# Prologue reordering: second-attention weight residuals and RMS statistics moved inside the first projection stage

A Trainium2 kernel in raw Bass, reviewed for correctness before it was run.

## The reference

~~~python
import numpy as np
import jax
import jax.numpy as jnp
def _softmax(x, axis=-1):
    return jax.nn.softmax(x, axis=axis)
def _gelu(x):
    return jax.nn.gelu(x, approximate=True)
def _silu(x):
    return jax.nn.silu(x)
def _sigmoid(x):
    return jax.nn.sigmoid(x)
def _layernorm(x, axis=-1, eps=1e-05):
    m = jnp.mean(x, axis=axis, keepdims=True)
    v = jnp.var(x, axis=axis, keepdims=True)
    return (x - m) / jnp.sqrt(v + eps)
def _scatter_add(tgt, idx, src, axis=0):
    return tgt.at[idx].add(src)
def _segment_sum(src, seg, n):
    return jax.ops.segment_sum(src, seg, n)
kernel_name = 'mk_recurrent_d1_jaxref_r8_9f6400'
def setup_inputs(seed: int=0):
    np.random.seed(seed)
    _w = jnp.asarray
    def _L0_attn_setup():
        import jax, jax.numpy as jnp
        import numpy as np
        E = 256
        H = 16
        HD = E // H
        CKV = 64
        CQ = 192
        RD = 64
        SCALE = 1.0 / np.sqrt(HD + RD)
        def _rope(qr, kr, offset=0):
            s = qr.shape[2]
            t = jnp.arange(offset, offset + s, dtype=jnp.float32)
            inv_freq = 1.0 / 10000.0 ** (jnp.arange(0, RD, 2, dtype=jnp.float32) / RD)
            freqs = t[:, None] * inv_freq[None, :]
            cos = jnp.concatenate([jnp.cos(freqs)] * 2, axis=-1)
            sin = jnp.concatenate([jnp.sin(freqs)] * 2, axis=-1)
            def rot(x):
                x1, x2 = (x[..., :RD // 2], x[..., RD // 2:])
                return jnp.concatenate([-x2, x1], axis=-1)
            return (qr * cos + rot(qr) * sin, kr * cos + rot(kr) * sin)
        key = jax.random.key(seed)
        ks = jax.random.split(key, 10)
        def w(k, out_d, in_d):
            return jax.random.normal(k, (out_d, in_d), jnp.float32) * (1.0 / np.sqrt(in_d))
        return {'x': jax.random.normal(ks[0], (2, 256, E), jnp.float32), 'w_dq': w(ks[1], CQ, E), 'w_uq': w(ks[2], H * HD, CQ), 'w_dkv': w(ks[3], CKV, E), 'w_uk': w(ks[4], H * HD, CKV), 'w_uv': w(ks[5], H * HD, CKV), 'w_qr': w(ks[6], H * RD, CQ), 'w_kr': w(ks[7], H * RD, E), 'w_out': w(ks[8], E, E)}
    _L0_attn_in = _L0_attn_setup()
    def _L0_ffn_setup():
        import jax, jax.numpy as jnp
        import numpy as np
        B, S, HID = (2, 256, 256)
        NUM_HEADS = 16
        HEAD_DIM = HID // NUM_HEADS
        NUM_EXPERTS = 8
        TOP_K = 2
        INTER = 512
        EPS = 1e-05
        def _rmsnorm(x, w, eps=EPS):
            return x * jax.lax.rsqrt(jnp.mean(x * x, axis=-1, keepdims=True) + eps) * w
        def _moe(x_flat, Wr, Wg, Wu, Wd):
            T = x_flat.shape[0]
            logits = x_flat @ Wr.T
            top_logits, top_idx = jax.lax.top_k(logits, TOP_K)
            probs = jax.nn.softmax(top_logits, axis=-1)
            cw = jnp.zeros((T, NUM_EXPERTS), x_flat.dtype)
            cw = cw.at[jnp.arange(T)[:, None], top_idx].add(probs)
            hg = jnp.einsum('eih,th->eti', Wg, x_flat)
            hu = jnp.einsum('eih,th->eti', Wu, x_flat)
            y = jnp.einsum('ehi,eti->eth', Wd, jax.nn.silu(hg) * hu)
            return jnp.einsum('eth,te->th', y, cw)
        key = jax.random.key(seed)
        ks = jax.random.split(key, 12)
        sd_h = 1.0 / np.sqrt(HID)
        sd_i = 1.0 / np.sqrt(INTER)
        return {'x': jax.random.normal(ks[0], (B, S, HID), jnp.float32), 'Wq': jax.random.normal(ks[1], (HID, HID), jnp.float32) * sd_h, 'Wk': jax.random.normal(ks[2], (HID, HID), jnp.float32) * sd_h, 'Wv': jax.random.normal(ks[3], (HID, HID), jnp.float32) * sd_h, 'Wo': jax.random.normal(ks[4], (HID, HID), jnp.float32) * sd_h, 'w_ln1': jnp.ones((HID,), jnp.float32), 'w_ln2': jnp.ones((HID,), jnp.float32), 'Wr': jax.random.normal(ks[5], (NUM_EXPERTS, HID), jnp.float32) * sd_h, 'Wg': jax.random.normal(ks[6], (NUM_EXPERTS, INTER, HID), jnp.float32) * sd_h, 'Wu': jax.random.normal(ks[7], (NUM_EXPERTS, INTER, HID), jnp.float32) * sd_h, 'Wd': jax.random.normal(ks[8], (NUM_EXPERTS, HID, INTER), jnp.float32) * sd_i}
    _L0_ffn_in = _L0_ffn_setup()
    _d = {'L0_attn_x': _L0_attn_in['x'], 'L0_attn_w_dq': _L0_attn_in['w_dq'], 'L0_attn_w_uq': _L0_attn_in['w_uq'], 'L0_attn_w_dkv': _L0_attn_in['w_dkv'], 'L0_attn_w_uk': _L0_attn_in['w_uk'], 'L0_attn_w_uv': _L0_attn_in['w_uv'], 'L0_attn_w_qr': _L0_attn_in['w_qr'], 'L0_attn_w_kr': _L0_attn_in['w_kr'], 'L0_attn_w_out': _L0_attn_in['w_out'], 'L0_ffn_Wq': _L0_ffn_in['Wq'], 'L0_ffn_Wk': _L0_ffn_in['Wk'], 'L0_ffn_Wv': _L0_ffn_in['Wv'], 'L0_ffn_Wo': _L0_ffn_in['Wo'], 'L0_ffn_w_ln1': _L0_ffn_in['w_ln1'], 'L0_ffn_w_ln2': _L0_ffn_in['w_ln2'], 'L0_ffn_Wr': _L0_ffn_in['Wr'], 'L0_ffn_Wg': _L0_ffn_in['Wg'], 'L0_ffn_Wu': _L0_ffn_in['Wu'], 'L0_ffn_Wd': _L0_ffn_in['Wd']}
    _x0 = _d['L0_attn_x']
    _d['L0_attn_x'] = jax.random.normal(jax.random.fold_in(jax.random.key(seed), 1), (8, 256, 256), dtype=_x0.dtype)
    del _x0
    return _d
def reference(L0_attn_x, L0_attn_w_dq, L0_attn_w_uq, L0_attn_w_dkv, L0_attn_w_uk, L0_attn_w_uv, L0_attn_w_qr, L0_attn_w_kr, L0_attn_w_out, L0_ffn_Wq, L0_ffn_Wk, L0_ffn_Wv, L0_ffn_Wo, L0_ffn_w_ln1, L0_ffn_w_ln2, L0_ffn_Wr, L0_ffn_Wg, L0_ffn_Wu, L0_ffn_Wd):
    def _L0_attn_ref(x, w_dq, w_uq, w_dkv, w_uk, w_uv, w_qr, w_kr, w_out):
        import jax, jax.numpy as jnp
        import numpy as np
        E = 256
        H = 16
        HD = E // H
        CKV = 64
        CQ = 192
        RD = 64
        SCALE = 1.0 / np.sqrt(HD + RD)
        def _rope(qr, kr, offset=0):
            s = qr.shape[2]
            t = jnp.arange(offset, offset + s, dtype=jnp.float32)
            inv_freq = 1.0 / 10000.0 ** (jnp.arange(0, RD, 2, dtype=jnp.float32) / RD)
            freqs = t[:, None] * inv_freq[None, :]
            cos = jnp.concatenate([jnp.cos(freqs)] * 2, axis=-1)
            sin = jnp.concatenate([jnp.sin(freqs)] * 2, axis=-1)
            def rot(x):
                x1, x2 = (x[..., :RD // 2], x[..., RD // 2:])
                return jnp.concatenate([-x2, x1], axis=-1)
            return (qr * cos + rot(qr) * sin, kr * cos + rot(kr) * sin)
        b, s, _ = x.shape
        c_q = x @ w_dq.T
        q_c = (c_q @ w_uq.T).reshape(b, s, H, HD).transpose(0, 2, 1, 3)
        c_kv = x @ w_dkv.T
        k_c = (c_kv @ w_uk.T).reshape(b, s, H, HD).transpose(0, 2, 1, 3)
        v = (c_kv @ w_uv.T).reshape(b, s, H, HD).transpose(0, 2, 1, 3)
        q_r = (c_q @ w_qr.T).reshape(b, s, H, RD).transpose(0, 2, 1, 3)
        k_r = (x @ w_kr.T).reshape(b, s, H, RD).transpose(0, 2, 1, 3)
        q_r, k_r = _rope(q_r, k_r, offset=0)
        q = jnp.concatenate([q_c, q_r], axis=-1)
        k = jnp.concatenate([k_c, k_r], axis=-1)
        attn = jnp.einsum('bhqd,bhkd->bhqk', q, k) * SCALE
        mask = jnp.triu(jnp.full((s, s), -jnp.inf, jnp.float32), k=1)
        attn = jax.nn.softmax((attn + mask).astype(jnp.float32), axis=-1).astype(q.dtype)
        out = jnp.einsum('bhqk,bhkd->bhqd', attn, v)
        out = out.transpose(0, 2, 1, 3).reshape(b, s, H * HD)
        return out @ w_out.T
    def _L0_ffn_ref(x, Wq, Wk, Wv, Wo, w_ln1, w_ln2, Wr, Wg, Wu, Wd):
        import jax, jax.numpy as jnp
        import numpy as np
        B, S, HID = (2, 256, 256)
        NUM_HEADS = 16
        HEAD_DIM = HID // NUM_HEADS
        NUM_EXPERTS = 8
        TOP_K = 2
        INTER = 512
        EPS = 1e-05
        def _rmsnorm(x, w, eps=EPS):
            return x * jax.lax.rsqrt(jnp.mean(x * x, axis=-1, keepdims=True) + eps) * w
        def _moe(x_flat, Wr, Wg, Wu, Wd):
            T = x_flat.shape[0]
            logits = x_flat @ Wr.T
            top_logits, top_idx = jax.lax.top_k(logits, TOP_K)
            probs = jax.nn.softmax(top_logits, axis=-1)
            cw = jnp.zeros((T, NUM_EXPERTS), x_flat.dtype)
            cw = cw.at[jnp.arange(T)[:, None], top_idx].add(probs)
            hg = jnp.einsum('eih,th->eti', Wg, x_flat)
            hu = jnp.einsum('eih,th->eti', Wu, x_flat)
            y = jnp.einsum('ehi,eti->eth', Wd, jax.nn.silu(hg) * hu)
            return jnp.einsum('eth,te->th', y, cw)
        b, s, hid = x.shape
        residual = x
        xn = _rmsnorm(x, w_ln1)
        q = (xn @ Wq.T).reshape(b, s, NUM_HEADS, HEAD_DIM)
        k = (xn @ Wk.T).reshape(b, s, NUM_HEADS, HEAD_DIM)
        v = (xn @ Wv.T).reshape(b, s, NUM_HEADS, HEAD_DIM)
        scale = 1.0 / np.sqrt(HEAD_DIM)
        attn = jnp.einsum('bqhd,bkhd->bhqk', q, k) * scale
        causal = jnp.tril(jnp.ones((s, s), bool))
        attn = jnp.where(causal[None, None], attn, -jnp.inf)
        attn = jax.nn.softmax(attn, axis=-1)
        h = jnp.einsum('bhqk,bkhd->bqhd', attn, v).reshape(b, s, hid)
        x = residual + h @ Wo.T
        residual = x
        xn = _rmsnorm(x, w_ln2)
        moe_out = _moe(xn.reshape(-1, hid), Wr, Wg, Wu, Wd).reshape(b, s, hid)
        return residual + moe_out
    x = L0_attn_x
    xn = _layernorm(x, axis=-1)
    s = _L0_attn_ref(xn, L0_attn_w_dq, L0_attn_w_uq, L0_attn_w_dkv, L0_attn_w_uk, L0_attn_w_uv, L0_attn_w_qr, L0_attn_w_kr, L0_attn_w_out)
    g = _silu(_L0_ffn_ref(xn, L0_ffn_Wq, L0_ffn_Wk, L0_ffn_Wv, L0_ffn_Wo, L0_ffn_w_ln1, L0_ffn_w_ln2, L0_ffn_Wr, L0_ffn_Wg, L0_ffn_Wu, L0_ffn_Wd))
    x = x + s * g
    return x
_drawn_inputs = setup_inputs
def setup_inputs(seed=0):
    import zlib
    import numpy as np
    out = dict(_drawn_inputs(seed))
    spreads = {'L0_ffn_w_ln1': (1.0, 0.2), 'L0_ffn_w_ln2': (1.0, 0.2)}
    factors = {}
    for name, (base, spread) in spreads.items():
        noise = np.random.default_rng([zlib.crc32(name.encode()), seed]).standard_normal(out[name].shape)
        drawn = base * np.exp(spread * noise) if base else spread * noise
        out[name] = jnp.asarray(drawn.astype(out[name].dtype))
    for name, factor in factors.items():
        out[name] = (out[name] * factor).astype(out[name].dtype)
    return out
~~~

## The kernel before

This version passed the check below.

Parts that the change does not touch are left out, as marked.

~~~python
from contextlib import ExitStack
import numpy as np
import concourse.bass as bass
from concourse import mybir
F32 = mybir.dt.float32
F32R = mybir.dt.float32r
BF16 = mybir.dt.bfloat16
U32 = mybir.dt.uint32
ALU = mybir.AluOpType
ACT = mybir.ActivationFunctionType
AX = mybir.AxisListType
P = 128
B, S, E = 8, 256, 256
H, D, RD = 16, 16, 64
CQ, CKV = 192, 64
RT = CQ // 2
NE, FF = 8, 512
T = B * S
TT = T // P
ET = E // P
HW = RD + D
MROW = HW
G = 4
NG = H // G
PADV = 32
ST = 64
MROW2 = 3 * D
V1 = D
QC, KC, VC = 0, H * HW, 2 * H * HW
Q2C = VC + H * D
V2C = Q2C + 2 * H * D
WC = V2C + H * D
CH = G * HW
EPS = 1e-5
BIG = -1e30
BOUND = 1e30
IT = FF // P
TC = 512
NC = T // TC
WG, WU, WD = 0, ET * FF, 2 * ET * FF
WE = WD + IT * E
# ... lines 42 to 44 left out
def build(nc, x, w_cols, w_dq, w_uqr, w_dkv, w_ukv, w_out, w_o, w_ln1, w_ln2, w_r, w_experts,
          cosines, sines, ident, mask, mask_t, seen_t, experts_iota, out):
    ctx = ExitStack()
    with ctx:
        def sb(name, shape, dt=F32, stack=ctx):
            return stack.enter_context(nc.sbuf_tensor(name, shape, dt))
        def sem(name):
            return ctx.enter_context(nc.semaphore(name))
        xn = sb("xn", [P, TT, E])
        s_dram = nc.dram_tensor("mla_branch", (T, E), F32).ap()
# ... lines 55 to 135 left out
        ps = [ctx.enter_context(nc.psum_tensor(f"ps{i}", [P, 512], F32)) for i in range(8)]
# ... lines 137 to 150 left out
        st_b = sem("stats_joined")
        powd = sem("rstd_ready")
        xnd = sem("xn_ready")
        msd = sem("mean_squares")
        rmd = sem("rms1_ready")
        xbd = sem("batch_copied")
        rbd = sem("rms1_copied")
# ... lines 158 to 242 left out
        N_DIRECT = 1 + ET
        N_COMB = ET * (NG + 1)
        EARLY = TT - 2
        LOADED = (slice(0, 2), slice(2, TT // 2), slice(TT // 2, TT))
        ROUTED = (slice(0, EARLY), slice(EARLY, TT))
        def normalised(t):
            return nc.vector.tensor_scalar(xn[:, t, :], xn[:, t, :], mv[:, t, 0:1], rstd[:, t:t + 1],
                                           ALU.subtract, ALU.mult)
        def bank2(u):
            return ps[(3, 2, 0)[u % 3]]
        def rope_part(w, m):
            return w[:, m, KC:VC].rearrange("p (h c) -> p h c", h=H)[:, :, 0:RD]
        block = ctx.enter_context(nc.Block())
        @block.sync
        def _(sp):
# ... lines 258 to 261 left out
            for t, loaded in zip(LOADED, s_x):
                sp.dma_start(xn[:, t, :], x.rearrange("(t p) e -> p t e", p=P)[:, t, :]).then_inc(loaded, 16)
            for dst, src in ((w_cols_raw[:, :, :], w_cols.rearrange("(m p) n -> p m n", p=P)),
                             (ln1[:, :], w_ln1)):
                sp.dma_start(dst, src).then_inc(s_w, 16)
            for dst, src in ((ln2[:, :], w_ln2),
# ... lines 268 to 301 left out
                for s in range(2):
                    sp.wait_ge(weld, 2 * i + s + 1)
                    sp.dma_start(raw[:, s, :],
                                 w_experts[bass.ds(2 * i + s + 2, 1), :, :].rearrange("o p n -> (o p) n")
                                 ).then_inc(rawd[s], 16)
            o_v = out.rearrange("(t p) e -> p t e", p=P)
            pieces = [slice(4 * j, 4 * j + 4) for j in range(NC - 1)] + [slice(TT - 4, TT - 2), slice(TT - 2, TT)]
            for j, t in enumerate(pieces):
                sp.wait_ge(fin, j + 1)
                sp.dma_start(o_v[:, t, :], xr[:, t, :]).then_inc(s_out, 16)
            sp.wait_ge(s_out, 16 * len(pieces))
        @block.gpsimd
        def _(pool):
            nc.gpsimd.memset(mhalf[:, :], -0.5)
            nc.gpsimd.memset(tok[:, :, :, RD:P], 0.0)
            nc.gpsimd.memset(v1[:, :, :, :], 0.0)
            nc.gpsimd.memset(v2[:, :, :, :], 0.0)
            nc.gpsimd.memset(ks[:, :, :, :].bitcast(F32), 0.0)
            nc.gpsimd.memset(qs[:, :, :, :].bitcast(F32), 0.0).then_inc(clear, 1)
            pool.wait_ge(clear, 1)
            nc.gpsimd.memset(v1[:, :, :, V1:V1 + 1], 1.0)
            nc.gpsimd.memset(v2[:, :, :, V1:V1 + 1], 1.0)
            nc.gpsimd.memset(tok[:, 1:4:2, :, MROW:MROW + 1], 1.0)
            nc.gpsimd.memset(ks[:, :, :, MROW2:MROW2 + 1].bitcast(F32), 1.0)
            nc.gpsimd.memset(qt2[:, :, :].bitcast(F32), 0.0).then_inc(clear, 1)
            def power(k, t):
                pool.wait_ge(st_b, t.stop + k + 1)
                nc.gpsimd.tensor_tensor(rstd[:, t], msq[:, t], mhalf[:, t], ALU.pow).then_inc(powd, 1)
            power(0, slice(0, 2))
            pool.wait_ge(wfh, 1)
            nc.gpsimd.tensor_tensor(rope_part(wl, 0), w_cols_raw[:, 0, 0:H * RD].rearrange("p (h c) -> p h c", h=H),
                                    rope_part(wh, 0).bitcast(F32), ALU.subtract).then_inc(wdonep, 1)
            power(1, slice(2, TT))
            pool.wait_ge(msd, 3)
            nc.gpsimd.tensor_tensor(rms1[:, :], msq[:, :], mhalf[:, :], ALU.pow).then_inc(rmd, 1)
            def rope_sums(b):
                for n in range(2 * 2 * NG):
                    wait(pool, roped, 16 * b + n + 1)
                    t = tok[:, n % 4, :, 0:RD]
                    nc.gpsimd.tensor_tensor(t, t, swp[:, n % 2, :, :], ALU.add).then_inc(tokd, 1)
            rope_sums(0)
            with pool.Fori(1, B) as b:
                rope_sums(b)
            for k, t in enumerate(ROUTED):
                pool.wait_ge(ms2, 2 * k + 2)
                nc.gpsimd.tensor_tensor(rstd[:, t], msq[:, t], mhalf[:, t], ALU.pow).then_inc(rm2, 1)
        def order(step_proj, step_tr, after):
            for i in range(2 * 9 + 2):
                if i < 18:
                    step_proj(i)
                if i >= 2 and (i - 2) % 9 != 8:
                    step_tr(i - 2, 8 * ((i - 2) // 9) + (i - 2) % 9)
                after.get(i, lambda: None)()
        @block.tensor
        def _(pe):
            def mm(o, a, m, start, stop, **k):
                return nc.tensor.matmul(o, a, m, start=start, stop=stop, skip_group_check=True, **k)
            def proj(o, c0, n, tt):
                t = slice(tt * P, (tt + 1) * P)
                k = 0
                for a, m in ((xth, wh), (xth, wl), (xtl, wh)):
                    for e in range(ET):
                        i = mm(o, a[:, e, t], m[:, e, c0:c0 + n], k == 0, k == 2 * 3 - 1)
                        k += 1
                return i
            def max_t(b, negm, mx, mtr):
                wait(pe, mx, 16 * b + H)
                for t in range(2):
                    i = nc.tensor.transpose(ps[2][0:H, t * P:(t + 1) * P], negm[:, t, :], idf[:, :])
                i.then_inc(mtr, 1)
            def project_heads(b, ov_, fa, on_, fb, of_, wo, od):
                def to_tokens():
                    wait(pe, ov_, NG * b + NG)
                    for tt in range(2):
                        for g in range(NG):
# ... lines 377 to 398 left out
            def transpose_x(b):
# ... lines 400 to 405 left out
                i.then_inc(tr0, 1)
            def stage_p1(b, after):
                wait(pe, v2d, b)
                wait(pe, xtld, b + 1)
                def step_proj(i):
                    tt, c = i // 9, i % 9
                    if i >= 2:
                        j = i - 2
                        if j % 9 == 8:
                            wait(pe, v1d, 2 * b + j // 9 + 1)
                        else:
                            wait(pe, roped, 16 * b + 8 * (j // 9) + j % 9 + 1)
                    if c < 8:
                        c0 = (QC, KC)[c % 2] + (c // 2) * CH
                        proj(ps[i % 2][:, 0:CH], c0, CH, tt).then_inc(p1d, 1)
                    else:
                        proj(ps[i % 2][:, 0:H * D], VC, H * D, tt).then_inc(p1d, 1)
                def step_tr(i, n):
# ... lines 424 to 433 left out
            def project_qk2(b, tt):
                if tt == 0:
                    wait(pe, roped, 16 * b + 16)
                else:
                    wait(pe, s2d, 4 * b + 2)
                proj(ps[0][:, :], Q2C, 2 * H * D, tt).then_inc(p2d, 1)
            def project_v2(b):
                wait(pe, v1d, 2 * b + 2)
                proj(ps[1][:, 0:H * D], V2C, H * D, 0)
                proj(ps[1][:, H * D:2 * H * D], V2C, H * D, 1).then_inc(p2d, 1)
            def stage_p2(b, after):
                max_t(b, negm1, mx1, mtr1)
                for u in range(8):
# ... lines 447 to 458 left out
                    i.then_inc(tr2, 1)
                    after.get(u, lambda: None)()
            def raw_scores(o, q, k):
                for t in range(2):
# ... lines 463 to 487 left out
            def heads(b, scores_t, st, ex_, exm, pv, ov_, v, before_h0, before_pv0, max_head, after):
# ... lines 489 to 501 left out
                for h in range(H):
# ... lines 503 to 507 left out
                    if h >= G and h % G == G - 1:
                        values(h // G - 1)
                    after.get(h, lambda: None)()
                max_head(H - 1)
                return lambda: values(NG - 1)
# ... lines 513 to 603 left out
            pe.wait_ge(combl, N_COMB)
            pe.wait_ge(wdone, 1)
            pe.wait_ge(wdonep, 1)
            stage_p1(0, {17: lambda: project_qk2(0, 0)})
# ... lines 608 to 639 left out
            def expert(e, s, first, final):
                def chunk(c, nxt, after):
                    for it in range(1, IT):
                        gate_up(e, s, c, it)
                        down(e, s, c, it - 1)
                        after.get(it, lambda: None)()
                    nxt()
                    down(e, s, c, IT - 1)
                if first:
# ... lines 649 to 655 left out
                    pe.wait_ge(x2ld, TT)
                with pe.Fori(1 if first else 0, NC - 1) as c:
                    chunk(c, lambda: gate_up(e, s, c + 1, 0), {})
                chunk(NC - 1, (lambda: None) if final else (lambda: gate_up(e + 1, 1 - s, 0, 0)), {})
            for step in close2(last):
                step()
# ... lines 662 to 672 left out
        def _(act):
# ... lines 674 to 678 left out
            def products_high(m):
                for c in range(NG + 1):
# ... lines 681 to 683 left out
                    if c < NG:
                        copy(wh[:, m, QC + c * CH:QC + (c + 1) * CH], o[:, 0:CH]).then_inc(combh, 1)
                    else:
                        copy(wh[:, m, KC:VC].rearrange("p (h c) -> p h c", h=H)[:, :, RD:HW],
                             o[:, 0:H * D].rearrange("p (h c) -> p h c", h=H))
                        copy(wh[:, m, VC:VC + H * D], o[:, H * D:2 * H * D]).then_inc(combh, 1)
            def x_high(b):
                wait(act, tr0, b + 1)
# ... lines 692 to 696 left out
            for m in range(ET):
                copy(rope_part(wh, m), w_cols_raw[:, m, 0:H * RD].rearrange("p (h c) -> p h c", h=H)).then_inc(wfh, 1)
            products_high(1)
            for m in range(ET):
                nc.scalar.activation(wh[:, m, Q2C:WC], w_cols_raw[:, m, H * RD:], ACT.Copy,
                                     scale=ln1[:, m:m + 1]).then_inc(wfh, 1)
            act.wait_ge(s_k, 16 * 6)
            copy(idb[:, :], idf[:, :]).then_inc(cast, 1)
# ... lines 705 to 713 left out
            def keep_back(b, fb, of_, od):
                wait(act, fb, b + 1)
                copy(otf[:, :, :].rearrange("p e t -> p (e t)"), ps[6][:, :]).then_inc(of_, 1)
            def rounded(b, g):
                wait(act, qke, 16 * b + 10 + 2 * (g // 2))
                wait(act, m1d, 16 * b + 2 * max(g - 1, 0))
                copy(kr[:, g % 2, :, :], kt[:, 2 * g:2 * g + 2, :]).then_inc(rkd, 1)
            def stage_p1(b, after):
                if not isinstance(b, int) or b > 0:
                    max_t2(b - 1)
# ... lines 724 to 735 left out
                order(step_proj, step_tr, after)
            def qk2_high(b, tt):
                wait(act, rbd, b + 1)
                wait(act, p2d, 3 * b + 1 + 2 * tt)
# ... lines 740 to 751 left out
            def stage_p2(b, after):
                max_t1(b)
                wait(act, st2, 16 * b)
                for u in range(8):
# ... lines 756 to 758 left out
                    if u % 2 == 0:
                        h0 = 8 * (u // 2 % 2)
                        copy(qt2[0:ST, h0:h0 + 8:2, t], a[0:ST, :, :]).then_inc(t2e, 1)
                    else:
                        copy(kt2[:, 4 * (u // 2 % 2):4 * (u // 2 % 2) + 4, t], a).then_inc(t2e, 1)
                    after.get(u, lambda: None)()
            def exps(b, st, ex_, pv, ov_, pv_before, fa_before, scale, after):
                pv_before()
# ... lines 767 to 771 left out
                for h in range(H):
# ... lines 773 to 778 left out
                    if h in (9, 13):
                        keep((h - 9) // G)
                    after.get(h, lambda: None)()
                keep(2)
                keep(3)
            act.wait_ge(clear, 2)
            def batch(b, first, more):
# ... lines 786 to 791 left out
                exps(b, st1, ex1, pv1, ov1, lambda: wait(act, pv2, NG * b), lambda: wait(act, fa2, b),
                     float(HW) ** -0.5, after)
                if more:
                    stage_p1(b + 1, {4: lambda: keep_back(b, fb1, of1, o1), 14: lambda: rounded(b + 1, 0),
                                     16: lambda: rounded(b + 1, 1)})
                    after = {h: lambda h=h: rounded(b + 1, h // 2 + 1) for h in range(2, H - 2, 2)}
                    after[1] = lambda: qk2_high(b + 1, 0)
                    after[11] = lambda: qk2_high(b + 1, 1)
                else:
                    max_t2(b)
                    after = {h: lambda h=h: scaled(h + 1) for h in range(EARLY - 1)}
                    def scaled3():
                        scaled(3)
                        keep_back(b, fb1, of1, o1)
                    after[2] = scaled3
                    scaled(0)
                exps(b, st2, ex2, pv2, ov2, lambda: wait(act, pv1, NG * b + NG), lambda: wait(act, fa1, b + 1),
                     float(D) ** -0.5, after)
                if not more:
                    keep_back(b, fb2, of2, o2)
            def scaled(t):
                wait(act, tr3, t + 1)
                wait(act, lgd, t - 1)
                wait(act, x2ld, t - 1)
                o = ps[t % 4] if t < EARLY else ps[6 + t % 2]
                for e in range(ET):
                    a = nc.scalar.activation(yt[:, t % 2, e, :], o[:, e * P:(e + 1) * P], ACT.Copy,
                                             scale=ln2[:, e:e + 1])
                a.then_inc(ytd, 1)
            act.wait_ge(wdonep, 1)
            act.wait_ge(cast, 2)
            act.wait_ge(wdone, N_DIRECT)
            stage_p1(0, {14: lambda: rounded(0, 0), 16: lambda: rounded(0, 1)})
            qk2_high(0, 0)
            for g in range(2, H // 2):
                rounded(0, g)
                if g == 6:
                    qk2_high(0, 1)
            batch(0, True, True)
            with act.Fori(1, last) as b:
                batch(b, False, True)
            batch(last, False, False)
            def silu(n, it):
                wait(act, gd, 4 * n + it + 1)
                wait(act, hfd, 4 * n + it - 1)
                nc.scalar.activation(sg[:, it % 2, :], ps[it % 2][:, :], ACT.Silu).then_inc(sgd, 1)
            def silus(n):
                for it in range(IT):
                    silu(n, it)
            for it in range(3):
                silu(0, it)
            for t in range(EARLY, TT):
                scaled(t)
            silu(0, 3)
            act.wait_ge(gch, 1)
            nc.scalar.activation(gate[:, 1, :], gate[:, 0, :], ACT.Exp).then_inc(gex, 1)
            silus(1)
            with act.Fori(2, NE * NC - NC + 1) as n:
                silus(n)
            def ffn_silu(j):
                act.wait_ge(yd, NE * NC - NC + j + 1)
                wait(act, mud, j)
                if j < NC - 1:
                    nc.scalar.activation(gl[:, :, :], xn[:, 4 * j:4 * j + 4, :], ACT.Silu).then_inc(gld, 1)
                else:
                    for k in range(2):
                        nc.scalar.activation(gl[:, 2 * k:2 * k + 2, :], xn[:, 4 * j + 2 * k:4 * j + 2 * k + 2, :],
                                             ACT.Silu).then_inc(gld, 1)
            for c in range(1, NC):
                for it in range(IT):
# ... lines 862 to 866 left out
        def _(dve):
            def copy(o, a):
                return nc.vector.tensor_copy(o, a)
            def minus(o, a, b):
                return nc.vector.tensor_tensor(o, a, b.bitcast(F32), ALU.subtract)
            def norm_stats(t):
                for i in range(t.start, t.stop):
                    nc.vector.bn_stats(stats[:, i, :], xn[:, i, :]).then_inc(st_a, 1)
            def variances(t, n):
                dve.wait_ge(st_a, t.stop)
                for i in range(t.start, t.stop):
                    nc.vector.bn_aggr(mv[:, i, :], stats[:, i, :]).then_inc(st_b, 1)
                dve.wait_ge(st_b, t.stop + n)
                nc.vector.tensor_scalar(msq[:, t], mv[:, t, 1], EPS, None, ALU.add).then_inc(st_b, 1)
            dve.wait_ge(s_x[0], 16)
            norm_stats(LOADED[0])
# ... lines 883 to 885 left out
            def products_low(m):
                for c in range(NG + 1):
                    w = (NG + 1) * m + c
                    dve.wait_ge(combh, w + 1)
                    o = ps[1 + w % 7]
                    if c < NG:
                        cs = slice(QC + c * CH, QC + (c + 1) * CH)
                        minus(wl[:, m, cs], o[:, 0:CH], wh[:, m, cs]).then_inc(combl, 1)
                    else:
                        kh, kl = (a[:, m, KC:VC].rearrange("p (h c) -> p h c", h=H)[:, :, RD:HW] for a in (wh, wl))
                        minus(kl, o[:, 0:H * D].rearrange("p (h c) -> p h c", h=H), kh)
                        cs = slice(VC, VC + H * D)
                        minus(wl[:, m, cs], o[:, H * D:2 * H * D], wh[:, m, cs]).then_inc(combl, 1)
            def copy_batch(b):
                wait(dve, tr0, b)
                copy(xb[:, :, :], xn[:, bass.ds(2 * b, 2), :]).then_inc(xbd, 1)
            def x_low(b):
                wait(dve, xthd, b + 1)
                minus(xtl[:, :, :].rearrange("p e t -> p (e t)"), ps[0][:, :],
                      xth[:, :, :].rearrange("p e t -> p (e t)")).then_inc(xtld, 1)
            dve.wait_ge(powd, 1)
            for t in range(2):
                normalised(t).then_inc(xnd, 1)
            dve.wait_ge(xnd, 2)
            copy_batch(0)
            products_low(0)
            x_low(0)
            dve.wait_ge(s_x[2], 16)
            norm_stats(LOADED[2])
            products_low(1)
            dve.wait_ge(wfh, 2)
            minus(rope_part(wl, 1), w_cols_raw[:, 1, 0:H * RD].rearrange("p (h c) -> p h c", h=H),
                  rope_part(wh, 1)).then_inc(wdone, 1)
            variances(slice(2, TT), 1)
            def mha_weights_low():
                for m in range(ET):
                    dve.wait_ge(wfh, ET + m + 1)
                    nc.vector.scalar_tensor_tensor(out=wl[:, m, Q2C:WC], in0=w_cols_raw[:, m, H * RD:],
                                                   scalar=ln1[:, m:m + 1], in1=wh[:, m, Q2C:WC].bitcast(F32),
                                                   op0=ALU.mult, op1=ALU.subtract).then_inc(wdone, 1)
            def copy_rms1(b):
                wait(dve, v2d, b)
                copy(rb[:, :], rms1[:, bass.ds(2 * b, 2)]).then_inc(rbd, 1)
            def close_heads(b, fa, rc, on_, od, keep):
                def normalise():
                    wait(dve, fa, b + 1)
                    for tt in range(2):
                        a = ps[6 + tt][:, :].rearrange("p (h c) -> p h c", h=H)
                        i = nc.vector.reciprocal(rec[:, tt, :], a[:, :, V1])
                    i.then_inc(rc, 1)
                    wait(dve, rc, b + 1)
                    for tt in range(2):
                        a = ps[6 + tt][:, :].rearrange("p (h c) -> p h c", h=H)
                        i = nc.vector.tensor_tensor(otk[:, tt, :, :], a[:, :, 0:D],
                                                    rec[:, tt, :].unsqueeze(2).broadcast_to([P, H, D]), ALU.mult)
                    i.then_inc(on_, 1)
                def kept():
                    wait(dve, od, b + 1)
                    keep(b)
                return normalise, kept
            def keep_s(b):
                wait(dve, sst, 16 * b)
                copy(s_b[:, :, :].rearrange("p t e -> p (t e)"), ps[7][:, :]).then_inc(sd, 1)
            def keep_x2(b):
                a = xn[:, bass.ds(2 * b, 2), :]
                nc.vector.tensor_tensor(a, ps[7][:, :].rearrange("p (t e) -> p t e", t=2), a, ALU.add).then_inc(x2d, 1)
            def close1(b):
                return close_heads(b, fa1, rc1, on1, o1, keep_s)
            def close2(b):
                return close_heads(b, fa2, rc2, on2, o2, keep_x2)
            def stage_p1(b, after):
                for n in range(16):
                    tt = n // 8
# ... lines 959 to 963 left out
                    nc.vector.tensor_tensor(tok[:, n % 4, :, 0:HW], a,
                                            cos_t[:, tt:tt + 1, :].broadcast_to([P, G, HW]), ALU.mult)
                    sw = a[:, :, 0:RD].rearrange("p h (s d) -> p h s d", s=2)[:, :, ::-1, :]
                    sn = sin_t[:, tt:tt + 1, :].broadcast_to([P, G, RD]).rearrange("p h (s d) -> p h s d", s=2)
                    nc.vector.tensor_tensor(swp[:, n % 2, :, :].rearrange("p h (s d) -> p h s d", s=2), sw, sn,
                                            ALU.mult).then_inc(roped, 1)
                    after.get(n, lambda: None)()
            def rounded(b, g):
                wait(dve, qke, 16 * b + 9 + 2 * (g // 2))
                wait(dve, m1d, 16 * b + 2 * max(g - 1, 0))
                copy(qr[:, g % 2, :, :], qt[:, 2 * g:2 * g + 2, :]).then_inc(rrd, 1)
            def stage_m1(b, after):
                wait(dve, mtr1, b)
                for h in range(H):
                    if h % 2 == 0 and 2 <= h < H - 2:
                        rounded(b, h // 2 + 1)
                    maxima(b, h, h, negm1, m1d, mx1)
                    after.get(h, lambda: None)()
            def splits(b):
                def both(a):
# ... lines 984 to 991 left out
            def stage_m2(b, after):
                wait(dve, mtr2, b)
                for h in range(H):
                    causal(b, h)
                    maxima(b, h, (h % 2) * (H // 2) + h // 2, negm2, m2d, mx2)
                    after.get(h, lambda: None)()
            def maxima(b, h, col, negm, md, mx):
                wait(dve, md, 16 * b + h + 1)
# ... lines 1000 to 1007 left out
            def low2(b, tt, a):
                o = (qs, ks)[a][:, tt, :, :]
                nc.vector.scalar_tensor_tensor(
                    out=o[:, :, (2 - a) * D:(3 - a) * D],
                    in0=ps[0][:, a * H * D:(a + 1) * H * D].rearrange("p (h c) -> p h c", h=H),
                    scalar=rb[:, tt:tt + 1], in1=o[:, :, 0:D].bitcast(F32),
                    op0=ALU.mult, op1=ALU.subtract).then_inc(s2d, 1)
            def odd_heads(b, i):
                wait(dve, tr2, 8 * b + 2 * i + 1)
# ... lines 1017 to 1020 left out
            def batch(b, first, more):
                normalise, kept = ((lambda: None),) * 2 if first else close2(b - 1)
                wait(dve, st2, 16 * b)
                odd_heads(b, 0)
# ... lines 1025 to 1038 left out
                if more:
                    normalise, kept = close1(b)
                    stage_p1(b + 1, {1: normalise, 7: kept, 12: lambda: rounded(b + 1, 0),
                                     14: lambda: rounded(b + 1, 1)})
                    stage_m1(b + 1, splits(b + 1))
                else:
                    dve.wait_ge(pv1, NG * B)
                    normalise, kept = close1(b)
# ... lines 1047 to 1055 left out
                            kept()
            def stats_x2(b):
                dve.wait_ge(x2d, b + 1)
                for t in range(2):
                    nc.vector.bn_stats(stats[:, bass.ds(2 * b + t, 1), :].rearrange("p o c -> p (o c)"),
                                       xn[:, bass.ds(2 * b + t, 1), :].rearrange("p o e -> p (o e)")).then_inc(st_c, 1)
            def mean_squares2(k):
                t = ROUTED[k]
                dve.wait_ge(st_c, t.stop)
                for i in range(t.start, t.stop):
                    nc.vector.bn_aggr(mv[:, i, :], stats[:, i, :]).then_inc(st_d, 1)
                dve.wait_ge(st_d, t.stop)
                nc.vector.tensor_tensor(msq[:, t], mv[:, t, 0], mv[:, t, 0], ALU.mult).then_inc(ms2, 1)
                dve.wait_ge(ms2, 2 * k + 1)
                nc.vector.scalar_tensor_tensor(out=msq[:, t], in0=msq[:, t], scalar=EPS, in1=mv[:, t, 1],
                                               op0=ALU.add, op1=ALU.add).then_inc(ms2, 1)
            def scale_tokens(t):
                wait(dve, rm2, 1 if t < EARLY else 2)
                wait(dve, tr3, t - 1)
                nc.vector.tensor_scalar(xb2[:, t % 2, :], xn[:, t, :], rstd[:, t:t + 1], None,
                                        ALU.mult).then_inc(xb2d, 1)
            def keep_columns(t):
                wait(dve, ytd, t + 1)
                cs = slice(t * P, (t + 1) * P)
                copy(x2h[:, :, cs], yt[:, t % 2, :, :]).then_inc(x2hd, 1)
                wait(dve, x2hd, t + 1)
                minus(x2l[:, :, cs], yt[:, t % 2, :, :], x2h[:, :, cs]).then_inc(x2ld, 1)
            def keep_logits(t):
                wait(dve, lgd, t + 1)
                o = ps[t % 4] if t < EARLY else ps[6 + t % 2]
                copy(lg[:, t, :], o[:, E:E + NE]).then_inc(lgk, 1)
            dve.wait_ge(s_k, 16 * 6)
            dve.wait_ge(clear, 2)
            mha_weights_low()
            dve.wait_ge(powd, 2)
            nc.vector.tensor_tensor(msq[:, :], mv[:, :, 1], rstd[:, :], ALU.mult).then_inc(msd, 1)
            dve.wait_ge(msd, 1)
            nc.vector.tensor_tensor(msq[:, :], msq[:, :], rstd[:, :], ALU.mult).then_inc(msd, 1)
            dve.wait_ge(msd, 2)
            nc.vector.tensor_scalar(msq[:, :], msq[:, :], EPS, None, ALU.add).then_inc(msd, 1)
            later = {n: lambda n=n: normalised(n + 2).then_inc(xnd, 1) for n in range(TT - 2)}
            stage_p1(0, {**later, TT - 2: lambda: rounded(0, 0), TT - 1: lambda: rounded(0, 1)})
            dve.wait_ge(rmd, 1)
            copy_rms1(0)
            dve.wait_ge(xnd, TT)
            stage_m1(0, splits(0))
            batch(0, True, True)
            with dve.Fori(1, last) as b:
                batch(b, False, True)
            batch(last, False, False)
            PIECES = 4
            def split_piece(e, s, k):
                cs = slice(k * WE // PIECES, (k + 1) * WE // PIECES)
                if k == 0:
                    wait(dve, rawd[s], 8 * e + 16 - 8 * s)
                    wait(dve, dd, 16 * (e - 1))
                copy(weh[:, s, cs], raw[:, s, cs]).then_inc(wehd, 1)
                wait(dve, wehd, PIECES * e + k + 1)
                i = minus(wel[:, s, cs], raw[:, s, cs], weh[:, s, cs])
                if k == PIECES - 1:
                    i.then_inc(weld, 1)
            def top_two(tiles):
                dve.wait_ge(lgk, tiles.stop)
                for t in tiles:
                    nc.vector.max(mx[:, t, :], lg[:, t, :]).then_inc(top, 1)
                    dve.wait_ge(top, 2 * t + 1)
                    nc.vector.max_index(ix[:, t, :], mx[:, t, :], lg[:, t, :]).then_inc(top, 1)
            def gates():
                dve.wait_ge(top, 2 * TT)
                nc.vector.tensor_tensor(gate[:, 0, :], mx[:, :, 1], mx[:, :, 0], ALU.subtract).then_inc(gch, 1)
                copy(ixf[:, :, :], ix[:, :, 0:2])
                dve.wait_ge(gch, 1)
                dve.wait_ge(gex, 1)
                nc.vector.tensor_scalar(gate[:, 0, :], gate[:, 1, :], 1.0, None, ALU.add).then_inc(gch, 1)
                dve.wait_ge(gch, 2)
                nc.vector.reciprocal(gate[:, 2, :], gate[:, 0, :]).then_inc(gch, 1)
                dve.wait_ge(gch, 3)
                nc.vector.tensor_tensor(gate[:, 3, :], gate[:, 1, :], gate[:, 2, :], ALU.mult).then_inc(gch, 1)
                dve.wait_ge(gch, 4)
                dve.wait_ge(iotd, 16)
                for j in range(2):
# ... lines 1137 to 1139 left out
                    nc.vector.tensor_tensor(pick[:, j, :, :], pick[:, j, :, :],
                                            gate[:, 2 + j, :].unsqueeze(2).broadcast_to([P, TT, NE]),
                                            ALU.mult).then_inc(gch, 1)
                    dve.wait_ge(gch, 6 + 2 * j)
                nc.vector.tensor_tensor(cw[:, :, :].rearrange("p n t -> p t n"), pick[:, 0, :, :], pick[:, 1, :, :],
                                        ALU.add).then_inc(cwd, 1)
                dve.wait_ge(cwd, 1)
            def product(n, it):
                dve.wait_ge(ud, n + 1)
                dve.wait_ge(sgd, n + 1)
                nc.vector.tensor_tensor(hf[:, it % 2, :], ps[2 + it % 2][:, :], sg[:, it % 2, :],
                                        ALU.mult).then_inc(hfd, 1)
                dve.wait_ge(hfd, n + 1)
                copy(hh[:, it % 2, :], hf[:, it % 2, :]).then_inc(hhd, 1)
                dve.wait_ge(hhd, n + 1)
                minus(hl[:, it % 2, :], hf[:, it % 2, :], hh[:, it % 2, :]).then_inc(hld, 1)
            def add_y(e, c):
                dve.wait_ge(dd, 16 * e + 4 * c + 4)
                for t in range(TC // P):
                    a = xn[:, bass.ds(4 * c + t, 1), :].rearrange("p o e -> p (o e)")
                    w_ = cw[:, bass.ds(e, 1), bass.ds(4 * c + t, 1)].rearrange("p a b -> p (a b)")
                    i = nc.vector.scalar_tensor_tensor(out=a, in0=ps[4 + t // 2][:, (t % 2) * E:(t % 2 + 1) * E],
                                                       scalar=w_, in1=a, op0=ALU.mult, op1=ALU.add)
                i.then_inc(yd, 1)
            def expert(e, s, first, final):
# ... lines 1165 to 1172 left out
                if not final:
                    c0 = 1 if first else 0
                    chunk(c0, 16 * e + 4 * c0, lambda k: split_piece(e + 1, 1 - s, k))
                    with dve.Fori(c0 + 1, NC) as c:
                        chunk(c, 16 * e + 4 * c, lambda k: None)
                else:
                    for c in range(NC):
                        chunk(c, 16 * e + 4 * c, lambda k: (c > 0 and k == 2) and result(c - 1, 4 * c - 4, 4 * c))
            def result(n, t0, t1):
# ... lines 1182 to 1184 left out
                nc.vector.tensor_tensor(s_tok[:, t, :], s_tok[:, t, :], gl[:, t0 % 4:t0 % 4 + t1 - t0, :],
                                        ALU.mult).then_inc(mud, 1)
                wait(dve, mud, n + 1)
                nc.vector.tensor_tensor(xr[:, t, :], xr[:, t, :], s_tok[:, t, :], ALU.add).then_inc(fin, 1)
            normalise, kept = close2(last)
            split_piece(0, 0, 0)
# ... lines 1191 to 1220 left out
def laid_out(f):
    a = {k: np.asarray(v) for k, v in f.items()}
    dt = np.float32
    def per_head(w, rows):
        return w.reshape(H, rows, w.shape[1])
    w_uqr = np.concatenate([per_head(a["L0_attn_w_qr"], RD), per_head(a["L0_attn_w_uq"], D)], 1).reshape(H * HW, CQ).T
    w_ukv = np.concatenate([a["L0_attn_w_uk"], a["L0_attn_w_uv"]], 0).T
    w_cols = np.concatenate([a["L0_attn_w_kr"], a["L0_ffn_Wq"], a["L0_ffn_Wk"], a["L0_ffn_Wv"]], 0).T
# ... lines 1229 to 1233 left out
    pos = np.arange(S, dtype=dt)
    inv = (1.0 / 10000.0 ** (np.arange(0, RD, 2, dtype=dt) / RD)).astype(dt)
    ang = (pos[:, None] * inv[None, :]).astype(dt)
    c, s = np.cos(ang), np.sin(ang)
    cosines = np.concatenate([c, c, np.ones((S, D), dt)], 1).reshape(2, P, HW).transpose(1, 0, 2)
    sines = np.concatenate([-s, s], 1).reshape(2, P, RD).transpose(1, 0, 2)
    i = np.arange(P)
    mask = np.where(i[None, :] > i[:, None], BIG, 0.0)
    consts = dict(cosines=cosines, sines=sines, ident=np.eye(P), mask=mask, mask_t=mask.T, seen_t=np.where(i[:, None] > i[None, :], 0.0, BOUND),
                  experts_iota=np.broadcast_to(np.arange(NE), (P, TT, NE)))
    r = dict(
# ... lines 1245 to 1249 left out
def kernel(**inputs):
# ... lines 1251 to 1254 left out
    args = {k: nc.dram_tensor(f"in_{k}", v.shape, mybir.dt.from_np(v.dtype), kind="ExternalInput").ap()
            for k, v in arrays.items()}
    out = nc.dram_tensor("out_0", (T, E), F32, kind="ExternalOutput").ap()
# ... lines 1258 to 1261 left out
~~~

## The change

The change shortens the path to the first projection stage. The Vector engine no longer finishes the residuals of the second attention's weights and the mean squares before rope chunk 0. It does the residuals after chunks 0 and 1, the mean squares after chunk 2, and normalises tile `n` after chunk `n`. GpSimd computes `rms1` after the first batch's rope sums, and the Scalar engine takes one key rounding before the first Q/K split, so neither engine stalls on the later statistics.

~~~diff
--- before.py
+++ after.py
@@ -331,16 +331,16 @@
             pool.wait_ge(wfh, 1)
             nc.gpsimd.tensor_tensor(rope_part(wl, 0), w_cols_raw[:, 0, 0:H * RD].rearrange("p (h c) -> p h c", h=H),
                                     rope_part(wh, 0).bitcast(F32), ALU.subtract).then_inc(wdonep, 1)
             power(1, slice(2, TT))
-            pool.wait_ge(msd, 3)
-            nc.gpsimd.tensor_tensor(rms1[:, :], msq[:, :], mhalf[:, :], ALU.pow).then_inc(rmd, 1)
             def rope_sums(b):
                 for n in range(2 * 2 * NG):
                     wait(pool, roped, 16 * b + n + 1)
                     t = tok[:, n % 4, :, 0:RD]
                     nc.gpsimd.tensor_tensor(t, t, swp[:, n % 2, :, :], ALU.add).then_inc(tokd, 1)
             rope_sums(0)
+            pool.wait_ge(msd, 3)
+            nc.gpsimd.tensor_tensor(rms1[:, :], msq[:, :], mhalf[:, :], ALU.pow).then_inc(rmd, 1)
             with pool.Fori(1, B) as b:
                 rope_sums(b)
             for k, t in enumerate(ROUTED):
                 pool.wait_ge(ms2, 2 * k + 2)
@@ -821,11 +821,12 @@
             act.wait_ge(wdonep, 1)
             act.wait_ge(cast, 2)
             act.wait_ge(wdone, N_DIRECT)
             stage_p1(0, {14: lambda: rounded(0, 0), 16: lambda: rounded(0, 1)})
-            qk2_high(0, 0)
             for g in range(2, H // 2):
                 rounded(0, g)
+                if g == 2:
+                    qk2_high(0, 0)
                 if g == 6:
                     qk2_high(0, 1)
             batch(0, True, True)
             with act.Fori(1, last) as b:
@@ -916,14 +917,13 @@
             dve.wait_ge(wfh, 2)
             minus(rope_part(wl, 1), w_cols_raw[:, 1, 0:H * RD].rearrange("p (h c) -> p h c", h=H),
                   rope_part(wh, 1)).then_inc(wdone, 1)
             variances(slice(2, TT), 1)
-            def mha_weights_low():
-                for m in range(ET):
-                    dve.wait_ge(wfh, ET + m + 1)
-                    nc.vector.scalar_tensor_tensor(out=wl[:, m, Q2C:WC], in0=w_cols_raw[:, m, H * RD:],
-                                                   scalar=ln1[:, m:m + 1], in1=wh[:, m, Q2C:WC].bitcast(F32),
-                                                   op0=ALU.mult, op1=ALU.subtract).then_inc(wdone, 1)
+            def mha_weights_low(m):
+                dve.wait_ge(wfh, ET + m + 1)
+                nc.vector.scalar_tensor_tensor(out=wl[:, m, Q2C:WC], in0=w_cols_raw[:, m, H * RD:],
+                                               scalar=ln1[:, m:m + 1], in1=wh[:, m, Q2C:WC].bitcast(F32),
+                                               op0=ALU.mult, op1=ALU.subtract).then_inc(wdone, 1)
             def copy_rms1(b):
                 wait(dve, v2d, b)
                 copy(rb[:, :], rms1[:, bass.ds(2 * b, 2)]).then_inc(rbd, 1)
             def close_heads(b, fa, rc, on_, od, keep):
@@ -1085,17 +1085,26 @@
                 o = ps[t % 4] if t < EARLY else ps[6 + t % 2]
                 copy(lg[:, t, :], o[:, E:E + NE]).then_inc(lgk, 1)
             dve.wait_ge(s_k, 16 * 6)
             dve.wait_ge(clear, 2)
-            mha_weights_low()
-            dve.wait_ge(powd, 2)
-            nc.vector.tensor_tensor(msq[:, :], mv[:, :, 1], rstd[:, :], ALU.mult).then_inc(msd, 1)
-            dve.wait_ge(msd, 1)
-            nc.vector.tensor_tensor(msq[:, :], msq[:, :], rstd[:, :], ALU.mult).then_inc(msd, 1)
-            dve.wait_ge(msd, 2)
-            nc.vector.tensor_scalar(msq[:, :], msq[:, :], EPS, None, ALU.add).then_inc(msd, 1)
-            later = {n: lambda n=n: normalised(n + 2).then_inc(xnd, 1) for n in range(TT - 2)}
-            stage_p1(0, {**later, TT - 2: lambda: rounded(0, 0), TT - 1: lambda: rounded(0, 1)})
+            def mean_squares():
+                dve.wait_ge(powd, 2)
+                nc.vector.tensor_tensor(msq[:, :], mv[:, :, 1], rstd[:, :], ALU.mult).then_inc(msd, 1)
+                dve.wait_ge(msd, 1)
+                nc.vector.tensor_tensor(msq[:, :], msq[:, :], rstd[:, :], ALU.mult).then_inc(msd, 1)
+                dve.wait_ge(msd, 2)
+                nc.vector.tensor_scalar(msq[:, :], msq[:, :], EPS, None, ALU.add).then_inc(msd, 1)
+            later = {n: lambda n=n: normalised(n).then_inc(xnd, 1) for n in range(2, TT)}
+            def after_chunk(n):
+                if n < ET:
+                    mha_weights_low(n)
+                else:
+                    if n == 2:
+                        mean_squares()
+                    later[n]()
+                if n >= TT - 2:
+                    rounded(0, n - TT + 2)
+            stage_p1(0, {n: lambda n=n: after_chunk(n) for n in range(TT)})
             dve.wait_ge(rmd, 1)
             copy_rms1(0)
             dve.wait_ge(xnd, TT)
             stage_m1(0, splits(0))
~~~

## The check

The check is the build for the chip, then a run in the instruction-level simulator with its race detector on. The run must end, and the outputs must be finite and agree with the reference within bounds. The ways it can end:

A. it passes
B. a data race: two accesses to the same memory (SBUF, PSUM or DRAM) that nothing orders, a PSUM bank conflict among them
C. a semaphore race: a wait that different increments can meet, or an increment or clear that is not ordered with a wait and can change what the wait sees
D. deadlock or hang: instructions wait on each other for ever, whether the build finds the cycle, the simulator stops, or the run times out
E. NaN or inf turns up in an output or on the way
F. wrong values: finite, but they differ from the reference by more than the check allows
G. a read of memory that was never written or still holds another tile's data, or an access out of bounds
H. the build refuses the kernel: no space, an operand or instruction that the hardware rules do not allow, or a check of the builder such as low-precision accumulation
I. the chip stops the program with an error

## The review, before the run

**Cycle through ACT's gate (checked first).** ACT still runs `act.wait_ge(wdone, N_DIRECT)` before `stage_p1(0)`, with N_DIRECT = 3.
- Increments 2 and 3 now come from `mha_weights_low(0)` and `(1)`, after DVE chunks 0 and 1, so those chunks must not need ACT's stage.
- PE's `step_proj(0)` and `(1)` have no `roped` wait, since that applies only for i >= 2. They need `combl`, `wdone >= 1`, `wdonep` and `xtld`, all earlier.
- Chunks 0 and 1 use fresh `tok` and `swp` slots.
- `mha_weights_low(m)` waits for `wfh` 3 and 4, which ACT posts before its gate.
- `wdone` therefore reaches 3 and ACT proceeds. The first reuse of a `tok` slot is chunk 4, well after that.

**GpSimd order.**
- `mean_squares()` after chunk 2 waits for `powd` 2. `power(1, ...)` precedes `rope_sums(0)` and needs `st_b` >= 18: 2+1 from the first variances, 14+1 from the second, all posted before chunk 0.
- `pool.wait_ge(msd, 3)` now follows the 16 rope sums. Left in front of them, it would have held the `swp` slot that chunk 2 needs before `msd` could rise. The move avoids that.
- DVE waits `rmd` 1 only after all 16 chunks, so Pool can finish `rope_sums(0)` and post it.

**Late weight residuals.** The first reader of `wl[:, :, Q2C:WC]` is `project_qk2(0, 0)`, in hook 17. It waits `roped` 16, posted by DVE long after both residuals. ACT's transposed evacuations also follow `wdone` 3. Earlier projections read only columns below Q2C, so PE reads and DVE writes are disjoint.

**Statistics and xn.**
- `msq` is overwritten only after `powd` 2, so both Pool reads are finished. The `msd` 1 and 2 waits between the in-place steps remain.
- Pool reads `msq` at `msd` 3, and the next writer, `mean_squares2`, comes after DVE has waited `rmd`.
- `normalised(2)` follows `mean_squares()` in the same hook, so `rstd` is ready.
- `later` covers tiles 2 to 15: 14 increments plus 2 give TT = 16. The k-th `xnd` increment still means the same tile, and `dve.wait_ge(xnd, TT)` is unchanged.
- `rms1` to `rb` is ordered by `rmd`, and `rb` to ACT by `rbd`.

**The moved `qk2_high(0, 0)`.**
- It now follows `rounded(0, 2)`, which waits `qke` 12 and `m1d` 2. So PE must score heads 0 and 1 before the split.
- Those heads use a group already rounded by ACT hook 14 and DVE hook n = 14.
- PE's second `project_qk2` waits `s2d` 2, which depends on this split. That closes a cycle if it is issued before head 1. Its hook is not shown, but ACT takes the matching `qk2_high(0, 1)` after `rounded(0, 6)`, at `m1d` 10, which suggests a late hook.
- If DVE waits for the split in an early hook, even after head 0, `maxima` for head 0 is already done, so PE can still produce head 1.

**Least trusted place.** The allocations are not shown, and `sb` takes a `stack`, so buffers may share memory. ACT's waits on `wdonep` and `wdone` look like protection for a reuse of `w_cols_raw`, and they still cover its later reads. New in this version, chunks 0 and 1 write `tok` and `swp` before `w_cols_raw` is fully read. `tok` is memset at the start without waiting for that load, so it cannot share the space. `swp` is not proved separate by the visible code, but no wait suggests it is shared.

**Other points.** `after_chunk` covers all 16 indices, and `rounded(0, 0)` and `rounded(0, 1)` stay at 14 and 15. Lambdas bind `n`. Shapes, dtypes and arithmetic are unchanged, so numerics should match. No PSUM bank gains a user.

Chances: A 87%, B 4%, C 1%, D 5%, E 0.5%, F 1%, G 0.5%, H 0.5%, I 0.5%.

Forecast: A.

## The result

The version passed the check.

## Which parts matter

Each of these was run through the same check:

- the change without its part at lines 335 to 336 (from `pool.wait_ge(msd, 3)`) of the kernel before: deadlocked ("DeadlockException: Deadlock detected! / simulate(): machine quiescent with 70 timeline(s) still parked — deadlock: /   core 0 I-161: parked on SemWait { wait: SyncWait { sync_type: semaphore, id: 119, ant_name: Some("mean_squares"), wait_mode: sem_ge_imm, wait_value: Some(3), wait_reg: None }, receive_overhead_ns: 35 }")

## Why

The run with a part left out decides the place of GpSimd's wait. With the change kept except for its part at `pool.wait_ge(msd, 3)`, the check deadlocked. The one parked wait printed is on `mean_squares` for value 3, and in the code shown only GpSimd waits for that semaphore at 3.

In code order, in that run:
- GpSimd, the waiter, has `pool.wait_ge(msd, 3)` before `rope_sums(0)`.
- The Vector engine, the holder, has rope chunks 0, 1 and 2 before the hook that calls `mean_squares()`, and only that call raises `msd` to 3.
- Chunk 2 writes `swp[:, n % 2, :, :]` at slot 0, the slot chunk 0 wrote and the first GpSimd sum reads. That sum posts the first `tokd`.

So GpSimd waits for the Vector engine's third `msd` increment, and the Vector engine, by the slot count, waits at chunk 2 for GpSimd's first sum. The chunk's own waits are among the lines left out. The hang fits such a wait: were chunks 0 to 2 free of GpSimd's sums, the hook would raise `msd` to 3 and the printed wait would end.

In the passing version `rope_sums(0)` comes first and needs only `roped`. The hook after chunk 2 runs, `msd` reaches 3, and GpSimd computes `rms1` after its sixteenth sum. The Vector engine first asks for it at `dve.wait_ge(rmd, 1)`, after all sixteen chunks. The version before had no cycle because it finished the three `msd` steps before `stage_p1(0, ...)`.

The other moved pieces have no run of their own:
- **The Scalar engine's gate.** `act.wait_ge(wdone, N_DIRECT)` needs 1 + ET = 3. One increment comes from the rope part of `wl`, and two now come from the hooks after chunks 0 and 1. Each waits for `wfh` 3 or 4, which the Scalar engine posts before its gate. Chunks 0 and 1 use fresh `tok` and `swp` slots, and TensorE steps 0 and 1 wait for no `roped`. Putting the residuals in late hooks would invite a second cycle (not run).
- **Residual columns.** The first read of `wl` from Q2C on is `project_qk2(0, 0)`, which waits for `roped` 16, posted after both residuals. Earlier projections stop below Q2C.
- **`rstd` before tile 2.** In the hook for n == 2, `mean_squares()` waits for `powd` 2 before `later[2]()` reads `rstd`. With the two swapped, no `powd` wait for the second power would stand before that read, and at most the chunk's hidden waits could order it (not run).
- **Counts.** `later` covers tiles 2 to 15, 14 increments after the first 2, which gives the 16 of `dve.wait_ge(xnd, TT)`.
- **Hook binding.** `lambda n=n: after_chunk(n)` fixes each index. Without the default every hook would run index 15, the residuals would never be issued, and `wdone` would stay at 1 (not run).
- **The first Q/K split.** `qk2_high(0, 0)` now follows `rounded(0, 2)`, which waits for `m1d` 2. Later batches take the split in hook 1 and the rounding in hook 2, so batch 0 has its own order.

The evidence does not settle which hidden waits make the new split order safe, nor whether that move was needed. It does not show the allocations either. The passing run with the race detector shows that they work together, not by which line.

## On a chip

The orderings named here are semaphore waits together with each engine's program order, some of the waits inferred from lines left out; nothing shown suggests a different result on a chip; no chip run is shown. Speed stays open: the Trainium skill's SBUF page ("SBUF — State Buffer") says a Vector instruction with two SBUF inputs contends with a GpSimd instruction that reads SBUF, and the moved residuals can now overlap GpSimd's rope sums.

## The review in hindsight

The forecast was right, and the step that decided it was this one: "Left in front of them, it would have held the `swp` slot that chunk 2 needs before `msd` could rise." The run without that part hung on exactly that wait. The review got there by setting GpSimd's order (wait, then sums) beside the Vector engine's (chunk 2, then `mean_squares()`) and counting the two `swp` slots.

The `wdone` count of 3 and the 16 `xnd` increments also follow from the printed lines. So does the wait for `st_b` 18, though the first `variances` call is among the lines left out.

It was weaker on `qk2_high(0, 0)`. "so PE can still produce head 1" takes for granted that nothing else holds TensorE before head 1, which the printed code does not show. The review did say that the hook of the second `project_qk2` was hidden and kept 5% for a hang, so the step was marked as open. Its least trusted place, a shared `w_cols_raw`, led to no fault in the run.

## What to carry to other kernels

When a producer moves into a hook of a pipelined loop, find every engine that waits for its result and see whether that engine also frees a buffer the loop needs before the hook. Count the slots: with two `swp` slots, a result produced after chunk 2 could not be awaited, ahead of that release, by the engine that releases chunk 0's slot. Move the wait behind that release as well, and check what the new place delays; here the same change with the wait left in front of the sums deadlocked.
